# A change to a kernel

A Trainium2 kernel in raw Bass. Each change is traced through the code before it is run; then its result is given, and at the end why.

## The inputs

From the reference program:

~~~python
kernel_name = 'mk_prb_d2_jaxref_r8_78e25d'
~~~

The reference program's inputs, by name, type and shape:

~~~text
L0_attn_x: float32 [8, 256, 256]
L0_attn_Wq: float32 [256, 256]
L0_attn_Wk: float32 [256, 256]
L0_attn_Wv: float32 [256, 256]
L0_attn_Wo: float32 [256, 256]
L0_ffn_gate_w: float32 [8, 256]
L0_ffn_shared_wg: float32 [352, 256]
L0_ffn_shared_wu: float32 [352, 256]
L0_ffn_shared_wd: float32 [256, 352]
L0_ffn_exp_wg: float32 [8, 176, 256]
L0_ffn_exp_wu: float32 [8, 176, 256]
L0_ffn_exp_wd: float32 [8, 256, 176]
L1_attn_W_d_q: float32 [85, 256]
L1_attn_b_d_q: float32 [85]
L1_attn_q_norm_g: float32 [85]
L1_attn_q_norm_b: float32 [85]
L1_attn_W_u_q: float32 [256, 85]
L1_attn_b_u_q: float32 [256]
L1_attn_W_d_kv: float32 [136, 256]
L1_attn_b_d_kv: float32 [136]
L1_attn_kv_norm_g: float32 [128]
L1_attn_kv_norm_b: float32 [128]
L1_attn_W_u_kv: float32 [384, 128]
L1_attn_b_u_kv: float32 [384]
L1_attn_W_o: float32 [256, 256]
L1_attn_b_o: float32 [256]
L1_ffn_gate_W_packed: int32 [2048, 128]
L1_ffn_gate_scales: float32 [2048, 8]
L1_ffn_up_W_packed: int32 [2048, 128]
L1_ffn_up_scales: float32 [2048, 8]
L1_ffn_down_W_packed: int32 [256, 1024]
L1_ffn_down_scales: float32 [256, 64]
~~~

## The kernel

This version passes the check below. Parts that the changes do not touch are left out, as marked.

~~~python
from contextlib import ExitStack
import concourse.bass as bass
from concourse import mybir
F32 = mybir.dt.float32
F32R = mybir.dt.float32r
BF16 = mybir.dt.bfloat16
F16 = mybir.dt.float16
I32 = mybir.dt.int32
U16 = mybir.dt.uint16
ALU = mybir.AluOpType
ACT = mybir.ActivationFunctionType
AX = mybir.AxisListType
P = 128
D = 256
KD = D // P
BATCHES, SEQ = 8, 256
TOKENS = BATCHES * SEQ
NT = 512
G = TOKENS // NT
EPS = 1e-5
E_FF, N_EXP, SH_FF = 176, 8, 352
XT = N_EXP * E_FF // P
ST = 3
ST_M = [128, 128, SH_FF - 256]
T0 = ST + XT
LN_AT = 5
ROUTE_SCALE = 2.5
DENOM = float(D) ** 0.5 / SEQ
MLP = 2048
T1 = MLP // P
H, DH, DN, DR = 16, 16, 8, 8
D_Q, D_KV = D // 3, D // 2
C_W = D_Q + D_KV + DR
SCALE = float(DH) ** -0.5
SLOT = 6 * DH
MASKED = -1e30
O_QKVO = 0
O_SG = 4 * KD * D
O_SU = O_SG + KD * SH_FF
O_SD = O_SU + KD * SH_FF
O_EG = O_SD + ST * D
O_EU = O_EG + KD * XT * P
O_ED = O_EU + KD * XT * P
W0_COLS = O_ED + XT * D
PIECES0 = [(o + i * w // 2, o + (i + 1) * w // 2) for o, w in (
    (0, O_SG), (O_SG, O_EG - O_SG), (O_EG, O_EU - O_EG), (O_EU, O_ED - O_EU), (O_ED, W0_COLS - O_ED)) for i in range(2)]
O_G4 = 0
O_U4 = KD * MLP
O_D4 = 2 * KD * MLP
A_DN = 0
A_UQ = A_DN + KD * 256
A_UKV = A_UQ + D
A_O = A_UKV + D + H * DN
WA_COLS = A_O + KD * D
STAGE = max(b - a for a, b in PIECES0)
SEL_PIECE = len(PIECES0)
QW = 512
NQ = 3 * MLP // QW
Q0 = T0
HB = 3
def transformer_blocks(nc, xT, w0, gateT, wa, biasc, biasq, biaskv, lng, bo, ones_c, sel_c, selm_c, ident_c, identb_c,
                       mask_c, rot_c, tie_c, q4, s4, x1s, w4s, out):
    ctx = ExitStack()
    with ctx:
        def sb(name, shape, dt, where=ctx):
            return where.enter_context(nc.sbuf_tensor(name, shape, dt))
        def sem(name):
            return ctx.enter_context(nc.semaphore(name))
        wh = sb("wh", [P, W0_COLS], F32R)
        wl = sb("wl", [P, W0_COLS], F32R)
        ah = sb("ah", [P, WA_COLS], F32R)
        al = sb("al", [P, WA_COLS], F32R)
        x = sb("x", [P, 2, KD, NT], F32)
        ones = sb("ones", [P, P], F32)
        epsb = sb("epsb", [P, 1], F32)
        identf = sb("identf", [P, P], F32)
        xc = sb("xc", [P, KD, NT], F32)
        sq = sb("sq", [P, KD, NT], F32)
        std = sb("std", [P, NT], F32)
        rstd = std
        xh = sb("xh", [P, KD, NT], F32R)
        xl = sb("xl", [P, KD, NT], F32R)
        act = sb("act", [P, 2, NT], F32)
        hf = sb("hf", [P, 2, NT], F32)
        hh = sb("hh", [P, HB, NT], F32R)
        hl = sb("hl", [P, HB, NT], F32R)
        c0 = ExitStack()
        cs = ExitStack()
        stage = sb("stage", [P, 2, STAGE], F32, cs)
        cs.close()
        words = sb("words", [P, QW], I32, c0)
        fbits = sb("fbits", [P, QW], I32, c0)
        sbits = sb("sbits", [P, QW], I32, c0)
        gval = sb("gval", [P, 2, QW], F32, c0)
        scl = sb("scl", [P, QW], F32, c0)
        wf = sb("wf", [P, QW], F32, c0)
        w4h = sb("w4h", [P, QW], F32R, c0)
        w4l = sb("w4l", [P, QW], F32R, c0)
        sel = sb("sel", [P, XT * P], F32R, c0)
        gw = sb("gw", [P, 2, KD, N_EXP], F32R, c0)
        gwf = sb("gwf", [P, KD, N_EXP], F32, c0)
        vs = sb("vs", [P, 2, NT], F32, c0)
        vhh = sb("vhh", [P, KD, NT], F32R, c0)
        vhl = sb("vhl", [P, KD, NT], F32R, c0)
        sig = sb("sig", [N_EXP, NT], F32, c0)
        sc = sb("sc", [P, 4, N_EXP], F32, c0)
        gt = sb("gt", [P, 4, N_EXP, N_EXP], F32, c0)
        ge = sb("ge", [P, 4, N_EXP, N_EXP], F32, c0)
        unit = sb("unit", [P, SEQ], F32, c0)
        tie = sb("tie", [P, N_EXP, N_EXP], F32, c0)
        rank = sb("rank", [P, 4, N_EXP], F32, c0)
        rw = sb("rw", [P, 4, N_EXP], F32, c0)
        rsum = sb("rsum", [P, 4], F32, c0)
        rrec = sb("rrec", [P, 4], F32, c0)
        rwn = sb("rwn", [P, 4, N_EXP], F32, c0)
        wT = sb("wT", [P, NT], F32R, c0)
        kv0 = sq
        kvt = vs
        vfl = hf
        c0.close()
        c1 = ctx
        bc = sb("bc", [P, C_W], F32, c1)
        bq = sb("bq", [P, D], F32, c1)
        bkv = sb("bkv", [P, D + H * DN], F32, c1)
        gb = sb("gb", [P, 4], F32, c1)
        bout = sb("bout", [P, KD], F32, c1)
        rot = sb("rot", [P, 2, H, 4], F32, c1)
        ident = sb("ident", [P, P], BF16, c1)
        maskq = sb("maskq", [P, P], BF16, c1)
        maskk = sb("maskk", [P, P], BF16, c1)
        selm = sb("selm", [P, H, P], BF16, c1)
        bst = sb("bst", [P, 4, 6], F32, c1)
        mv = sb("mv", [P, 4, 2], F32, c1)
        cstd = sb("cstd", [P, 4], F32, c1)
        crs = sb("crs", [P, 4], F32, c1)
        rt = sb("rt", [P, 4, 2, H, 4], F32, c1)
        v3 = sb("v3", [P, 2, H, 3, DH + 1], BF16, c1)
        qT = sb("qT", [P, H, SEQ], BF16, c1)
        kT = sb("kT", [P, H, SEQ], BF16, c1)
        mx = sb("mx", [P, 2, H], F32, c1)
        nm = sb("nm", [P, 2, 2, H], BF16, c1)
        mT = sb("mT", [P, SEQ], BF16, c1)
        c2 = ExitStack()
        qs = sb("qs", [P, 2, H, SLOT], BF16, c2)
        ks = sb("ks", [P, 2, H, SLOT], BF16, c2)
        c2.close()
        ph = sb("ph", [P, 6, NT], F16)
        pl = sb("pl", [P, 6, NT], F16)
        flat = lambda t: t[:, :, :].rearrange("p a b -> p (a b)")
        kf = xc[:, 0, :].rearrange("p (t h d) -> p t h d", t=2, h=H)
        vf = xc[:, 1, :].rearrange("p (t h d) -> p t h d", t=2, h=H)
        qf = flat(sq)[:, 0:2 * H * DH].rearrange("p (t h d) -> p t h d", t=2, h=H)
        c = flat(sq)[:, KD * NT - 2 * C_W:].rearrange("p (t n) -> p t n", t=2)
        cn = c
        ctf = std[:, :].rearrange("p (w t) -> p w t", w=2)
        cth, ctl = hh[:, 0:2, SEQ:], hl[:, 0:2, SEQ:]
        yh, yl = hh[:, 0:2, 0:SEQ], hl[:, 0:2, 0:SEQ]
        ex = hf
        y = act[:, 0, :].rearrange("p (i h d) -> p i h d", i=2, h=H)
        ys = act[:, 1, 0:8 * (DH + 1)].rearrange("p (x d) -> p x d", x=8)
        yr = act[:, 1, NT - 8:]
        qbuf = [[qs, qf, qT], [ks, kf, kT]]
        acc = ctx.enter_context(nc.psum_tensor("acc", [P, KD, NT], F32))
        ring = [ctx.enter_context(nc.psum_tensor(f"ring{i}", [P, NT], F32)) for i in range(4)]
        pm = ctx.enter_context(nc.psum_tensor("pm", [P, NT], F32))
        pv = ctx.enter_context(nc.psum_tensor("pv", [P, NT], F32))
        s_x = sem("x_in")
        s_const = sem("constants_in")
        s_stage = [sem(f"weights_in{i}") for i in range(2)]
        s_whi = sem("weights_hi")
        s_wlo = [sem(f"weights_split{i}") for i in range(2)]
        s_gwh = sem("gate_hi")
        s_prep = sem("small_set_up")
        s_mean, s_xc, s_sq, s_var, s_std = map(sem, ("mean", "centred", "squares", "variance", "deviation"))
        s_rstd, s_xn, s_xh, s_xl = map(sem, ("inverse_deviation", "normed", "normed_hi", "normed_split"))
        s_xdone = sem("normed_used")
        s_v, s_k, s_q = map(sem, ("v_product", "k_product", "q_product"))
        s_vs, s_kv, s_scan, s_vh, s_vhh, s_vhl = map(
            sem, ("v_scaled", "kv", "kv_summed", "vhat", "vhat_hi", "vhat_split"))
        s_oproj = sem("vhat_used")
        s_lg, s_sig, s_st, s_rk, s_wt, s_wth, s_wtl = map(
            sem, ("logits", "scores", "scores_turned", "route_steps", "weights_turned", "weights_hi_in",
                  "weights_lo_in"))
        s_gu, s_act, s_wbc, s_h, s_hw, s_hh, s_hl, s_dn = map(
            sem, ("gate_up", "activated", "route_spread", "gated", "routed", "h_hi", "h_split", "h_used"))
        s_res = sem("residual")
        s_out = sem("stored")
        s_words, s_scl, s_bits, s_val, s_sgn, s_w, s_w4h, s_w4l = map(
            sem, ("words_in", "scales_in", "bit_steps", "values", "signs", "w4", "w4_hi", "w4_split"))
        s_w4out, s_w4in = sem("w4_stored"), sem("w4_in")
        s_cps, s_c, s_bn, s_cstd, s_crs, s_cn, s_ctr, s_ct, s_cth, s_ctl = map(
            sem, ("latents", "latents_biased", "latent_stats", "latent_deviation", "latent_inverse",
                  "latents_normed", "latents_turned", "latents_affine", "latents_hi", "latents_split"))
        s_qkv, s_qkvb, s_rope, s_split, s_copy = map(
            sem, ("qkv", "qkv_biased", "rotary_steps", "split_steps", "slots_copied"))
        s_tr, s_evA, s_evD = map(sem, ("slots_turned", "turned_by_act", "turned_by_dve"))
        s_s, s_mx, s_nm, s_mtr, s_mT = map(sem, ("score_bank", "score_max", "max_split", "max_turned", "max_in"))
        s_sT, s_e, s_ph, s_pl, s_y, s_yst, s_yn = map(
            sem, ("score_bank_turned", "exponentials", "probs_hi", "probs_split", "y_bank", "y_steps", "y_normed"))
        s_ytr, s_yh, s_yl, s_ao = map(sem, ("y_turned", "y_hi", "y_split", "y_used"))
        SETUP0, SETUP1 = 4, 3
        def xg(n):
            return x[:, n % 2, :, :]
        def x1_at(g):
            return x1s[:, :, g * NT:(g + 1) * NT]
        pieces = [(w0[:, a:b], wh[:, a:b], wl[:, a:b]) for a, b in PIECES0]
        pieces.append((sel_c, sel[:, :], None))
        pieces += [(wa[:, a:b], ah[:, a:b], al[:, a:b]) for a, b in ((0, WA_COLS // 2), (WA_COLS // 2, WA_COLS))]
        staged = lambda n: stage[:, n % 2, 0:pieces[n][0].shape[1]]
        lo_of = {0: [n for n in range(0, len(pieces), 2) if n != SEL_PIECE], 1: list(range(1, len(pieces), 2))}
        def w0k(off, width, k, a, b):
            return slice(off + k * width + a, off + k * width + b)
        consts = [(ones, ones_c), (identf, ident_c)]
        def w4_at(dst, n, j):
            if n < 8:
                off = (O_G4, O_U4)[n // 4] + j * MLP + (n % 4) * QW
                return dst[:, off:off + QW]
            v = dst[:, O_D4:O_D4 + T1 * D].rearrange("p (c j d) -> p c j d", c=T1 // 2, j=2)
            return v[:, 2 * (n - 8):2 * (n - 8) + 2, j, :]
        block = ctx.enter_context(nc.Block())
        @block.sync
        def _(sp):
            sp.dma_start(xg(0), xT[:, :, 0:NT]).then_inc(s_x, 16)
            for t, src in consts:
                sp.dma_start(t[:, :], src).then_inc(s_const, 16)
            sp.dma_start(gwf[:, :, :], gateT).then_inc(s_const, 16)
            sp.dma_start(tie[:, :, :], tie_c).then_inc(s_const, 16)
            for n, (src, _, _) in enumerate(pieces):
                if n - 2 == SEL_PIECE:
                    sp.wait_ge(s_whi, SEL_PIECE + 1)
                elif n >= 2:
                    sp.wait_ge(s_wlo[n % 2], lo_of[n % 2].index(n - 2) + 1)
                sp.dma_start(staged(n), src).then_inc(s_stage[n % 2], 16)
                if n == 1:
                    sp.wait_ge(s_x, 16)
                    sp.dma_start(xg(1), xT[:, :, NT:2 * NT]).then_inc(s_x, 16)
            for i in range(2):
                sp.wait_ge(s_wlo[i], len(lo_of[i]))
            for k in range(2 * NQ + 2):
                if k % 2 == 0 and k < 2 * NQ:
                    if k:
                        sp.wait_ge(s_bits, 3 * k)
                    sp.dma_start(words[:, :], q4[:, k // 2, :]).then_inc(s_words, 16)
                if k >= 2:
                    sp.wait_ge(s_w4l, k - 1)
                    for i, part in enumerate((w4h, w4l)):
                        sp.dma_start(w4_at(w4s[i], (k - 2) // 2, k % 2), part[:, :].bitcast(F32)).then_inc(s_w4out, 16)
                if k % 2 == 0 and k < 2 * NQ:
                    if k:
                        sp.wait_ge(s_w, k)
                    sp.dma_start(scl[:, :], s4[:, k // 2, :]).then_inc(s_scl, 16)
            sp.wait_ge(s_w4out, 64 * NQ)
            def w4_load(a, b):
                for i, dst in enumerate((wh, wl)):
                    sp.dma_start(dst[:, a:b].bitcast(F32), w4s[i][:, a:b]).then_inc(s_w4in, 16)
            sp.wait_ge(s_oproj, G)
            w4_load(0, O_SG)
            sp.wait_ge(s_res, G)
            for t, src in ((bc[:, :], biasc.partition_broadcast(P)), (bq[:, :], biasq.partition_broadcast(P)),
                           (bkv[:, :], biaskv.partition_broadcast(P)), (gb[:, :], lng), (bout[:, :], bo),
                           (rot[:, :, :, :], rot_c), (ident[:, :], identb_c.bitcast(BF16)),
                           (maskq[:, :], mask_c[0].bitcast(BF16)), (maskk[:, :], mask_c[1].bitcast(BF16)),
                           (selm[:, :, :], selm_c.bitcast(BF16))):
                sp.dma_start(t, src).then_inc(s_const, 16)
            sp.dma_start(x1_at(G - 1), xg(G - 1)).then_inc(s_out, 16)
            sp.wait_ge(s_dn, T0 * G)
            w4_load(O_SG, 3 * KD * MLP)
            for n in range(G, 2 * G + 1):
                if n > G:
                    sp.wait_ge(s_res, n)
                    sp.dma_start(out[:, :, (n - 1 - G) * NT:(n - G) * NT], xg(n - 1)).then_inc(s_out, 16)
                sp.wait_ge(s_out, 16 * n)
                if n + 1 < 2 * G:
                    sp.dma_start(xg(n + 1), x1_at(n + 1 - G)).then_inc(s_x, 16)
        @block.tensor
        def _(pe):
            def prod(o, lo_hi_w, x_hi, x_lo, first, last):
                w_hi, w_lo = lo_hi_w
                pe.matmul(o, w_hi, x_hi, start=first, stop=False, skip_group_check=True)
                pe.matmul(o, w_lo, x_hi, start=False, stop=False, skip_group_check=True)
                return pe.matmul(o, w_hi, x_lo, start=False, stop=last, skip_group_check=True)
            def ln_mean(n):
                pe.wait_ge(s_x, 16 * (n + 1))
                for k in range(KD):
                    mm = pe.matmul(pm[:, :], ones[:, :], xg(n)[:, k, :], start=k == 0, stop=k == KD - 1)
                mm.then_inc(s_mean, 1)
            def ln_var(n):
                pe.wait_ge(s_sq, n + 1)
                for k in range(KD):
                    mm = pe.matmul(pm[:, :], ones[:, :], sq[:, k, :], start=k == 0, stop=k == KD - 1)
                mm.then_inc(s_var, 1)
            def normed(n):
                pe.wait_ge(s_xl, n + 1)
                pe.wait_ge(s_xh, n + 1)
            def w(off, width, k, a, b):
                s = w0k(off, width, k, a, b)
                return wh[:, s], wl[:, s]
            def down(tile_no, off, kt, rows, last):
                pe.wait_ge(s_hl, tile_no + 1)
                b = tile_no % HB
                for m in range(KD):
                    s = w0k(off, D, kt, m * P, (m + 1) * P)
                    mm = prod(acc[:, m, :], (wh[0:rows, s], wl[0:rows, s]), hh[0:rows, b, :], hl[0:rows, b, :],
                              False, last)
                mm.then_inc(s_dn, 1)
# ... lines 306 to 372 left out
                def down0(u):
                    down(g * T0 + u, O_SD if u < ST else O_ED, u if u < ST else u - ST, ST_M[u] if u < ST else P,
                         u == T0 - 1)
# ... lines 376 to 394 left out
            for g in range(G):
                normed(G + g)
                for hb in range(2):
# ... lines 398 to 467 left out
                    def probs(hg, nb=nb):
                        for part in range(3):
                            f = 3 * hg + part
                            if f >= 4:
                                pe.wait_ge(s_e, 12 * nb + f - 3)
                            elif f == 0:
                                pe.wait_ge(s_mx, 12 * nb + 12)
                            kt = 0 if part < 2 else 1
                            heads = range(4 * hg + 2 * part, 4 * hg + 2 * part + 2) if kt == 0 else \
                                range(4 * hg, 4 * hg + 4)
                            width = SEQ - kt * P
# ... lines 479 to 519 left out
                    pe.wait_ge(s_yl, nb + 1)
                    if hb == 0:
                        pe.wait_ge(s_res, G + g)
                    for m in range(KD):
                        for k in range(KD):
                            s = w0k(A_O, D, k, m * P, (m + 1) * P)
                            mm = prod(acc[:, m, hb * SEQ:(hb + 1) * SEQ], (ah[:, s], al[:, s]), yh[:, k, :],
                                      yl[:, k, :], hb == 0 and k == 0, False)
                    mm.then_inc(s_ao, 1)
                def gate_up1(t):
                    n = T0 * G + g * T1 + t
                    if t >= 2:
                        pe.wait_ge(s_h, n - 1)
                    else:
                        pe.wait_ge(s_e, 24 * (g + 1))
                    for o, off in ((2 * (t % 2), O_G4), (2 * (t % 2) + 1, O_U4)):
                        for k in range(KD):
                            mm = prod(ring[o][:, :], w(off, MLP, k, t * P, (t + 1) * P), xh[:, k, :], xl[:, k, :],
                                      k == 0, k == KD - 1)
                    mm.then_inc(s_gu, 1)
                if g == 0:
                    pe.wait_ge(s_w4in, 64)
                for t in range(T1):
                    gate_up1(t)
                    if t >= 2:
                        down(T0 * G + g * T1 + t - 2, O_D4, t - 2, P, False)
                    if g < G - 1 and t == LN_AT:
                        ln_mean(G + g + 1)
                    if g < G - 1 and t == LN_AT + 3:
                        ln_var(G + g + 1)
                for t in (T1 - 2, T1 - 1):
                    down(T0 * G + g * T1 + t, O_D4, t, P, t == T1 - 1)
        @block.scalar
        def _(a):
            def ln_square(n):
                a.wait_ge(s_xc, n + 1)
                a.activation(sq[:, :, :], xc[:, :, :], ACT.Square).then_inc(s_sq, 1)
            def ln_std(n):
                a.wait_ge(s_var, n + 1)
                a.activation(std[:, :], pm[:, :], ACT.Sqrt, bias=epsb[:, :]).then_inc(s_std, 1)
            def ln_hi(n):
                a.wait_ge(s_xn, n + 1)
                if n >= 1:
                    a.wait_ge(s_gu, T0 * n if n <= G else T0 * G + T1 * (n - G))
                a.activation(xh[:, :, :], xc[:, :, :], ACT.Copy).then_inc(s_xh, 1)
            def weights(*which):
                for n in which:
                    a.wait_ge(s_stage[n % 2], 16 * (n // 2 + 1))
                    a.activation(pieces[n][1], staged(n), ACT.Copy).then_inc(s_whi, 1)
            def dequant(k):
                if 2 <= k < 2 * NQ + 2:
                    a.wait_ge(s_w, k - 1)
                    if k >= 3:
                        a.wait_ge(s_w4out, 32 * (k - 2))
                    a.activation(w4h[:, :], wf[:, :], ACT.Copy).then_inc(s_w4h, 1)
                if 0 <= k < 2 * NQ:
                    a.wait_ge(s_bits, 3 * (k + 1))
                    a.activation(gval[:, k % 2, :], fbits[:, :].bitcast(F32), ACT.Copy, bias=-1.0,
                                 scale=8.0).then_inc(s_val, 1)
            def activate(n, g_t, rows, func):
                a.wait_ge(s_gu, n + 1)
                if n >= 2:
                    a.wait_ge(s_h, n - 1)
                a.activation(act[0:rows, n % 2, :], ring[2 * (g_t % 2)][0:rows, :], func).then_inc(s_act, 1)
            def split_h(n, rows, routed):
                if routed is None:
                    a.wait_ge(s_h, n + 1)
                else:
                    a.wait_ge(s_hw, routed + 1)
                if n >= HB:
                    a.wait_ge(s_dn, n - HB + 1)
                a.activation(hh[0:rows, n % HB, :], hf[0:rows, n % 2, :], ACT.Copy).then_inc(s_hh, 1)
            weights(0)
            ln_square(0)
            weights(1)
            a.wait_ge(s_const, 64)
            a.activation(gw[:, 0, :, :], gwf[:, :, :], ACT.Copy).then_inc(s_gwh, 1)
            a.wait_ge(s_prep, SETUP0)
            ln_std(0)
            ln_hi(0)
            for g in range(G):
                if g == 0:
                    weights(2)
                for m in range(KD):
                    a.wait_ge(s_v, 2 * g + m + 1)
                    a.activation(vs[:, m, :], ring[(0, 3)[m]][:, :], ACT.Copy, scale=DENOM).then_inc(s_vs, 1)
                    if g == 0 and m == 0:
                        weights(3)
                if g >= 1:
                    a.wait_ge(s_res, g)
                    a.dma_start(x1_at(g - 1), xg(g - 1)).then_inc(s_out, 16)
                if g == 0:
                    weights(4)
                a.wait_ge(s_lg, g + 1)
                a.activation(sig[:, :], pm[0:N_EXP, :], ACT.Sigmoid).then_inc(s_sig, 1)
                for m in range(KD):
                    a.wait_ge(s_vh, 2 * g + m + 1)
                    if g >= 1 and m == 0:
                        a.wait_ge(s_oproj, g)
                    a.activation(vhh[:, m, :], vfl[:, m, :], ACT.Copy).then_inc(s_vhh, 1)
                if g == 0:
                    weights(5, 6)
                a.wait_ge(s_wt, g + 1)
                if g >= 1:
                    a.wait_ge(s_wbc, XT * g)
                a.activation(wT[0:N_EXP, :], pm[0:N_EXP, :], ACT.Copy).then_inc(s_wth, 1)
                if g >= 1:
                    a.wait_ge(s_out, 16 * g)
# ... lines 628 to 643 left out
            for g in range(G):
                for hb in range(2):
                    nb = 2 * g + hb
                    a.wait_ge(s_bn, 8 * (nb + 1))
                    a.activation(cstd[:, :], mv[:, :, 1], ACT.Sqrt, bias=epsb[:, :]).then_inc(s_cstd, 1)
                    for which in range(2):
                        a.wait_ge(s_ct, 2 * nb + which + 1)
                        rows = (D_Q, P)[which]
                        a.activation(cth[0:rows, which, :], ctf[0:rows, which, :], ACT.Copy).then_inc(s_cth, 1)
                    for f in range(0, 8, 2):
                        a.wait_ge(s_tr, 8 * nb + f + 1)
                        a.activation(qbuf[f // 4][2][0:SLOT, 4 * (f % 4):4 * (f % 4) + 4, :].rearrange("p h t -> p (h t)"),
                                     ring[f % 4][0:SLOT, :].bitcast(BF16), ACT.Copy).then_inc(s_evA, 1)
                    a.wait_ge(s_mtr, nb + 1)
                    a.activation(mT[0:2 * H, :], pm[:, :].bitcast(BF16)[0:2 * H, 0:SEQ], ACT.Copy).then_inc(s_mT, 1)
                    for f in range(12):
                        n = 12 * nb + f
                        a.wait_ge(s_sT, n + 1)
                        if f == 0 and hb == 0:
                            a.wait_ge(s_hl, T0 * G + T1 * g)
                        if n >= 2:
                            a.wait_ge(s_ph, n - 1)
                            a.wait_ge(s_pl, n - 1)
                        a.activation(ex[:, n % 2, :], ring[f % 4][:, :], ACT.Exp, scale=SCALE).then_inc(s_e, 1)
                    a.wait_ge(s_ytr, nb + 1)
                    if nb >= 1:
                        a.wait_ge(s_ao, nb)
                    a.activation(yh[:, :, :], pm[:, :].rearrange("p (k t) -> p k t", k=KD), ACT.Copy).then_inc(s_yh, 1)
                for t in range(T1):
                    n = T0 * G + g * T1 + t
                    activate(n, t, P, ACT.Gelu_apprx_tanh)
                    if t >= 1:
                        split_h(n - 1, P, None)
                    if g < G - 1 and t == LN_AT + 2:
                        ln_square(G + g + 1)
                    if g < G - 1 and t == LN_AT + 4:
                        ln_std(G + g + 1)
                split_h(T0 * G + g * T1 + T1 - 1, P, None)
                if g < G - 1:
                    ln_hi(G + g + 1)
        @block.gpsimd
        def _(pool):
            def low(dst, src, hi):
                return pool.tensor_tensor(dst, src, hi.bitcast(F32), ALU.subtract)
            def split_h(n, rows):
                pool.wait_ge(s_hh, n + 1)
                low(hl[0:rows, n % HB, :], hf[0:rows, n % 2, :], hh[0:rows, n % HB, :]).then_inc(s_hl, 1)
            def weights(*which):
                for n in which:
                    pool.wait_ge(s_whi, n + 1)
                    low(pieces[n][2], staged(n), pieces[n][1]).then_inc(s_wlo[1], 1)
            def dequant(k):
                if 2 <= k < 2 * NQ + 2:
                    pool.wait_ge(s_w4h, k - 1)
                    low(w4l[:, :], wf[:, :], w4h[:, :]).then_inc(s_w4l, 1)
                if 1 <= k < 2 * NQ + 1:
                    pool.wait_ge(s_sgn, 2 * k)
                    pool.wait_ge(s_scl, 16 * ((k - 1) // 2 + 1))
                    if k >= 2:
                        pool.wait_ge(s_w4l, k - 1)
                    pool.tensor_tensor(wf[:, :], gval[:, (k - 1) % 2, :], scl[:, :], ALU.mult).then_inc(s_w, 1)
            weights(1, 3, 5, 7)
            for g in range(G):
                for t in range(T0):
                    split_h(g * T0 + t, ST_M[t] if t < ST else P)
                    if g == 0 and t < 2:
                        weights((9, SEL_PIECE + 1)[t])
                    dequant(g * T0 + t - Q0)
            pool.wait_ge(s_prep, SETUP0 + SETUP1)
            for g in range(G):
                for hb in range(2):
                    nb = 2 * g + hb
                    for step, t, a0, b0 in ((1, qs, 0, 1), (2, ks, 0, 2), (1, qs, 0, 4), (2, ks, 0, 5), (7, qs, 2, 3),
                                            (8, ks, 1, 3)):
                        pool.wait_ge(s_split, 12 * nb + step)
                        pool.tensor_copy(t[:, :, :, b0 * DH:(b0 + 1) * DH],
                                         t[:, :, :, a0 * DH:(a0 + 1) * DH]).then_inc(s_copy, 1)
                    for f in range(12):
                        n = 12 * nb + f
                        slot = 3 * (f // 3 % 2) + f % 3
                        pool.wait_ge(s_ph, n + 1)
                        pool.tensor_tensor(pl[:, slot, :], ex[:, n % 2, :], ph[:, slot, :],
                                           ALU.subtract).then_inc(s_pl, 1)
                for t in range(T1):
                    split_h(T0 * G + g * T1 + t, P)
        @block.vector
        def _(v):
            def sub(dst, src, hi):
                return v.tensor_tensor(dst, src, hi.bitcast(F32), ALU.subtract)
            def ln_centre(n):
                v.wait_ge(s_x, 16 * (n + 1))
                v.wait_ge(s_mean, n + 1)
                mean = pm[:, :].unsqueeze(1).to_broadcast([P, KD, NT])
                v.tensor_tensor(xc[:, :, :], xg(n), mean, ALU.subtract).then_inc(s_xc, 1)
            def ln_scale(n):
                v.wait_ge(s_std, n + 1)
                v.reciprocal(rstd[:, :], std[:, :]).then_inc(s_rstd, 1)
                v.wait_ge(s_rstd, n + 1)
                v.tensor_tensor(xc[:, :, :], xc[:, :, :], rstd[:, :].unsqueeze(1).to_broadcast([P, KD, NT]),
                                ALU.mult).then_inc(s_xn, 1)
            def ln_lo(n):
                v.wait_ge(s_xh, n + 1)
                sub(xl[:, :, :], xc[:, :, :], xh[:, :, :]).then_inc(s_xl, 1)
            def weights(*which):
                for n in which:
                    v.wait_ge(s_whi, n + 1)
                    sub(pieces[n][2], staged(n), pieces[n][1]).then_inc(s_wlo[0], 1)
            u32 = mybir.dt.uint32
            def dequant(k):
                if 1 <= k < 2 * NQ + 1:
                    v.wait_ge(s_val, k)
                    val = gval[:, (k - 1) % 2, :]
                    v.scalar_tensor_tensor(out=val, in0=fbits[:, :].bitcast(F32), scalar=4.0, in1=val, op0=ALU.mult,
                                           op1=ALU.min).then_inc(s_sgn, 1)
                    v.wait_ge(s_sgn, 2 * k - 1)
                    v.tensor_tensor(val.bitcast(u32), val.bitcast(u32), sbits[:, :].bitcast(u32),
                                    ALU.bitwise_or).then_inc(s_sgn, 1)
                if 0 <= k < 2 * NQ:
                    j = k % 2
                    v.wait_ge(s_words, 16 * (k // 2 + 1))
                    if k:
                        v.wait_ge(s_sgn, 2 * k)
                    w32, f32 = words[:, :].bitcast(u32), fbits[:, :].bitcast(u32)
                    v.tensor_scalar(f32, w32, 22 - 4 * j, 7 << 22, ALU.logical_shift_left,
                                    ALU.bitwise_and).then_inc(s_bits, 1)
                    v.tensor_scalar(sbits[:, :].bitcast(u32), w32, 28 - 4 * j, 1 << 31, ALU.logical_shift_left,
                                    ALU.bitwise_and).then_inc(s_bits, 1)
                    v.wait_ge(s_bits, 3 * k + 2)
                    v.tensor_scalar(f32, f32, 124 << 23, None, ALU.bitwise_or).then_inc(s_bits, 1)
            def gated(n, t, rows):
                v.wait_ge(s_act, n + 1)
                if n >= 2:
                    v.wait_ge(s_hl, n - 1)
                v.tensor_tensor(hf[0:rows, n % 2, :], act[0:rows, n % 2, :], ring[2 * (t % 2) + 1][0:rows, :],
                                ALU.mult).then_inc(s_h, 1)
# ... lines 779 to 813 left out
                r = 11 * g
                v.wait_ge(s_st, g + 1)
                v.tensor_copy(sc[:, :, :].rearrange("p t e -> p (t e)"), pv[:, 0:4 * N_EXP]).then_inc(s_rk, 1)
                v.wait_ge(s_rk, r + 1)
                other = sc[:, :, :].unsqueeze(2).to_broadcast([P, 4, N_EXP, N_EXP])
                own = sc[:, :, :].unsqueeze(3).to_broadcast([P, 4, N_EXP, N_EXP])
                v.tensor_tensor(gt[:, :, :, :], other, own, ALU.is_gt).then_inc(s_rk, 1)
                v.tensor_tensor(ge[:, :, :, :], other, own, ALU.is_ge).then_inc(s_rk, 1)
                v.wait_ge(s_rk, r + 3)
                v.tensor_tensor(ge[:, :, :, :], ge[:, :, :, :],
                                tie[:, :, :].unsqueeze(1).to_broadcast([P, 4, N_EXP, N_EXP]),
                                ALU.mult).then_inc(s_rk, 1)
                v.wait_ge(s_rk, r + 4)
                v.tensor_tensor(gt[:, :, :, :], gt[:, :, :, :], ge[:, :, :, :], ALU.max).then_inc(s_rk, 1)
                v.wait_ge(s_rk, r + 5)
                v.tensor_reduce(rank[:, :, :], gt[:, :, :, :], AX.X, ALU.add).then_inc(s_rk, 1)
                v.wait_ge(s_rk, r + 6)
                v.scalar_tensor_tensor(out=rw[:, :, :], in0=rank[:, :, :], scalar=1.5, in1=sc[:, :, :],
                                       op0=ALU.is_lt, op1=ALU.mult).then_inc(s_rk, 1)
                v.wait_ge(s_rk, r + 7)
                v.tensor_reduce(rsum[:, :], rw[:, :, :], AX.X, ALU.add).then_inc(s_rk, 1)
                v.wait_ge(s_rk, r + 8)
                v.tensor_scalar(rsum[:, :], rsum[:, :], 1e-20, None, ALU.add).then_inc(s_rk, 1)
                v.wait_ge(s_rk, r + 9)
                v.reciprocal(rrec[:, :], rsum[:, :]).then_inc(s_rk, 1)
                v.wait_ge(s_rk, r + 10)
                v.scalar_tensor_tensor(out=rwn[:, :, :], in0=rw[:, :, :], scalar=ROUTE_SCALE,
                                       in1=rrec[:, :].unsqueeze(2).to_broadcast([P, 4, N_EXP]),
                                       op0=ALU.mult, op1=ALU.mult).then_inc(s_rk, 1)
                if g == 0:
                    weights(6)
                v.wait_ge(s_wth, g + 1)
                sub(wT[32:32 + N_EXP, :], pm[0:N_EXP, :], wT[0:N_EXP, :]).then_inc(s_wtl, 1)
                for t in range(T0):
                    n = g * T0 + t
                    gated(n, t, ST_M[t] if t < ST else P)
                    if g == 0 and t in (0, 2):
                        weights(8 if t == 0 else SEL_PIECE + 2)
                    if t >= ST:
                        e = g * XT + t - ST
                        v.wait_ge(s_h, n + 1)
                        v.wait_ge(s_wbc, e + 1)
                        v.tensor_tensor(hf[:, n % 2, :], hf[:, n % 2, :], pv[:, :], ALU.mult).then_inc(s_hw, 1)
                    dequant(n - Q0)
                    if t == LN_AT + 1:
                        ln_centre(g + 1)
                    if t == LN_AT + 5:
                        ln_scale(g + 1)
                ln_lo(g + 1)
                v.wait_ge(s_dn, T0 * (g + 1))
                v.tensor_tensor(xg(g), xg(g), acc[:, :, :], ALU.add).then_inc(s_res, 1)
            v.wait_ge(s_res, G)
            v.wait_ge(s_w4out, 64 * NQ)
            v.memset(v3[:, :, :, :, DH:], 0.0).then_inc(s_prep, 1)
            v.wait_ge(s_prep, SETUP0 + 1)
            v.memset(v3[:, :, :, 0, DH:], 1.0).then_inc(s_prep, 1)
            v.memset(mT[:, :], 0.0).then_inc(s_prep, 1)
            v.wait_ge(s_prep, SETUP0 + SETUP1)
            v.wait_ge(s_const, 16 * 14)
            for g in range(G):
                for hb in range(2):
                    nb = 2 * g + hb
                    for t in range(2):
                        v.wait_ge(s_cps, 2 * nb + t + 1)
                        v.tensor_tensor(c[:, t, :], ring[t][:, 0:C_W], bc[:, :], ALU.add).then_inc(s_c, 1)
                    v.wait_ge(s_c, 2 * nb + 2)
                    seg = (slice(0, D_Q), slice(D_Q, D_Q + D_KV))
                    for t in range(2):
                        for w in range(2):
                            v.bn_stats(bst[:, 2 * t + w, :], c[:, t, seg[w]]).then_inc(s_bn, 1)
                    v.wait_ge(s_bn, 8 * nb + 4)
                    for i in range(4):
                        v.bn_aggr(mv[:, i, :], bst[:, i, :]).then_inc(s_bn, 1)
                    v.wait_ge(s_cstd, nb + 1)
                    v.wait_ge(s_bn, 8 * nb + 8)
                    v.reciprocal(crs[:, :], cstd[:, :]).then_inc(s_crs, 1)
                    v.wait_ge(s_crs, nb + 1)
                    for t in range(2):
                        for w in range(2):
                            i = 2 * t + w
                            v.tensor_scalar(cn[:, t, seg[w]], c[:, t, seg[w]], mv[:, i, 0:1], crs[:, i:i + 1],
                                            ALU.subtract, ALU.mult).then_inc(s_cn, 1)
                    v.wait_ge(s_ctr, nb + 1)
                    for w, rows in ((0, D_Q), (1, P)):
                        v.tensor_scalar(ctf[0:rows, w, :], pm[0:rows, w * SEQ:(w + 1) * SEQ], gb[0:rows, 2 * w:2 * w + 1],
                                        gb[0:rows, 2 * w + 1:2 * w + 2], ALU.mult, ALU.add).then_inc(s_ct, 1)
                    for w, rows in ((0, D_Q), (1, P)):
                        v.wait_ge(s_cth, 2 * nb + w + 1)
                        sub(ctl[0:rows, w, :], ctf[0:rows, w, :], cth[0:rows, w, :]).then_inc(s_ctl, 1)
                    for t in range(2):
                        v.wait_ge(s_qkv, 2 * nb + t + 1)
                        heads = lambda ap: ap.rearrange("p (h d) -> p h d", h=H)
                        kvp, kvb = heads(ring[2 + t][:, 0:D + H * DN]), heads(bkv[:, :])
                        v.tensor_tensor(qf[:, t, :, :], heads(ring[t][:, 0:D]), heads(bq[:, :]),
                                        ALU.add).then_inc(s_qkvb, 1)
                        v.tensor_tensor(kf[:, t, :, 0:DN], kvp[:, :, 0:DN], kvb[:, :, 0:DN], ALU.add).then_inc(s_qkvb, 1)
                        v.tensor_tensor(vf[:, t, :, :], kvp[:, :, DN:], kvb[:, :, DN:], ALU.add).then_inc(s_qkvb, 1)
                    v.wait_ge(s_qkvb, 6 * (nb + 1))
                    x1, x2 = qf[:, :, :, DN:DN + 4], qf[:, :, :, DN + 4:]
                    cos, sin = (rot[:, i, :, :].unsqueeze(1).to_broadcast([P, 2, H, 4]) for i in range(2))
                    for i, (xx, tt) in enumerate(((x1, cos), (x2, sin), (x1, sin), (x2, cos))):
                        v.tensor_tensor(rt[:, i, :, :, :], xx, tt, ALU.mult).then_inc(s_rope, 1)
                    v.wait_ge(s_rope, 7 * nb + 4)
                    v.tensor_tensor(x1, rt[:, 0, :, :, :], rt[:, 1, :, :, :], ALU.add).then_inc(s_rope, 1)
                    v.tensor_tensor(x2, rt[:, 3, :, :, :], rt[:, 2, :, :, :], ALU.subtract).then_inc(s_rope, 1)
# ... lines 919 to 955 left out
                    def probs(hg, nb=nb):
                        for part in range(3):
                            n = 12 * nb + 3 * hg + part
                            v.wait_ge(s_e, n + 1)
                            if hg >= 2:
                                v.wait_ge(s_y, 4 * nb + hg - 1)
                            v.tensor_copy(ph[:, 3 * (hg % 2) + part, :], ex[:, n % 2, :]).then_inc(s_ph, 1)
                    def normalize(hg, nb=nb):
                        n = 4 * nb + hg
# ... lines 965 to 1000 left out
def _layouts(i):
# ... lines 1002 to 1005 left out
    def rows2(w):
        return w.reshape(P, KD, -1)
    def tiles(w, n):
        full = np.zeros((n * P, w.shape[1]), f)
        full[:w.shape[0]] = w
        return full.reshape(n, P, -1).transpose(1, 0, 2)
# ... lines 1012 to 1027 left out
    order = np.array([2 * ((t // 2) * P + p) + t % 2 for t in range(T1) for p in range(P)])
    up = lambda w: w[order].T.reshape(P, 4, QW)
    down = a["L1_ffn_down_W_packed"].T[:, perm].reshape(8, P, D).transpose(1, 0, 2).reshape(P, 4, QW)
    q4 = np.concatenate([up(a["L1_ffn_gate_W_packed"]), up(a["L1_ffn_up_W_packed"]), down], 1)
    ups = lambda w: np.repeat(w[order].T, 16, 0).reshape(P, 4, QW)
    downs = np.repeat(a["L1_ffn_down_scales"].T[:, perm], 16, 0).reshape(8, P, D).transpose(1, 0, 2).reshape(P, 4, QW)
    s4 = np.concatenate([ups(a["L1_ffn_gate_scales"]), ups(a["L1_ffn_up_scales"]), downs], 1)
    bf16 = lambda c: (c.view(np.uint32) >> 16).astype(np.uint16)
# ... lines 1036 to 1055 left out
def kernel(**inputs):
# ... lines 1057 to 1061 left out
    for name, a in _layouts(inputs).items():
        a = np.ascontiguousarray(a)
        arrays[name] = a
        args[name] = nc.dram_tensor(name, a.shape, mybir.dt.from_np(a.dtype), kind="ExternalInput").ap()
    args["out"] = nc.dram_tensor("out", (P, KD, TOKENS), F32, kind="ExternalOutput").ap()
    args["x1s"] = nc.dram_tensor("x1s", (P, KD, TOKENS), F32, kind="Internal").ap()
    args["w4s"] = nc.dram_tensor("w4s", (2, P, 3 * KD * MLP), F32, kind="Internal").ap()
# ... lines 1069 to 1073 left out
~~~

## The check

Each version is built for the chip and then run in the instruction-level simulator with its race detector on. The run must end, and the outputs must be finite and agree with the reference within bounds. A version can fail by a data race, a semaphore race, a deadlock, NaN or inf, wrong values, a read of memory that it has not written, or a refusal by the build. The simulator fills memory that was never written with NaN and refuses most reads of bytes that still belong to an earlier tile.

## Change 1, to the kernel above

~~~diff
--- before.py
+++ after.py
@@ -94,8 +94,8 @@
         gval = sb("gval", [P, 2, QW], F32, c0)
         scl = sb("scl", [P, QW], F32, c0)
         wf = sb("wf", [P, QW], F32, c0)
-        w4h = sb("w4h", [P, QW], F32R, c0)
-        w4l = sb("w4l", [P, QW], F32R, c0)
+        w4h = sb("w4h", [P, 2, QW], F32R, c0)
+        w4l = sb("w4l", [P, 2, QW], F32R, c0)
         sel = sb("sel", [P, XT * P], F32R, c0)
         gw = sb("gw", [P, 2, KD, N_EXP], F32R, c0)
         gwf = sb("gwf", [P, KD, N_EXP], F32, c0)
@@ -187,7 +187,7 @@
         s_out = sem("stored")
         s_words, s_scl, s_bits, s_val, s_sgn, s_w, s_w4h, s_w4l = map(
             sem, ("words_in", "scales_in", "bit_steps", "values", "signs", "w4", "w4_hi", "w4_split"))
-        s_w4out, s_w4in = sem("w4_stored"), sem("w4_in")
+        s_w4out, s_w4in = [sem(f"w4_stored{i}") for i in range(2)], sem("w4_in")
         s_cps, s_c, s_bn, s_cstd, s_crs, s_cn, s_ctr, s_ct, s_cth, s_ctl = map(
             sem, ("latents", "latents_biased", "latent_stats", "latent_deviation", "latent_inverse",
                   "latents_normed", "latents_turned", "latents_affine", "latents_hi", "latents_split"))
@@ -244,12 +244,14 @@
                 if k >= 2:
                     sp.wait_ge(s_w4l, k - 1)
                     for i, part in enumerate((w4h, w4l)):
-                        sp.dma_start(w4_at(w4s[i], (k - 2) // 2, k % 2), part[:, :].bitcast(F32)).then_inc(s_w4out, 16)
+                        sp.dma_start(w4_at(w4s[i], (k - 2) // 2, k % 2), part[:, k % 2, :].bitcast(F32)).then_inc(
+                            s_w4out[k % 2], 16)
                 if k % 2 == 0 and k < 2 * NQ:
                     if k:
                         sp.wait_ge(s_w, k)
                     sp.dma_start(scl[:, :], s4[:, k // 2, :]).then_inc(s_scl, 16)
-            sp.wait_ge(s_w4out, 64 * NQ)
+            for i in range(2):
+                sp.wait_ge(s_w4out[i], 32 * NQ)
             def w4_load(a, b):
                 for i, dst in enumerate((wh, wl)):
                     sp.dma_start(dst[:, a:b].bitcast(F32), w4s[i][:, a:b]).then_inc(s_w4in, 16)
@@ -569,9 +571,9 @@
             def dequant(k):
                 if 2 <= k < 2 * NQ + 2:
                     a.wait_ge(s_w, k - 1)
-                    if k >= 3:
-                        a.wait_ge(s_w4out, 32 * (k - 2))
-                    a.activation(w4h[:, :], wf[:, :], ACT.Copy).then_inc(s_w4h, 1)
+                    if k >= 4:
+                        a.wait_ge(s_w4out[k % 2], 32 * (k // 2 - 1))
+                    a.activation(w4h[:, k % 2, :], wf[:, :], ACT.Copy).then_inc(s_w4h, 1)
                 if 0 <= k < 2 * NQ:
                     a.wait_ge(s_bits, 3 * (k + 1))
                     a.activation(gval[:, k % 2, :], fbits[:, :].bitcast(F32), ACT.Copy, bias=-1.0,
@@ -695,7 +697,7 @@
             def dequant(k):
                 if 2 <= k < 2 * NQ + 2:
                     pool.wait_ge(s_w4h, k - 1)
-                    low(w4l[:, :], wf[:, :], w4h[:, :]).then_inc(s_w4l, 1)
+                    low(w4l[:, k % 2, :], wf[:, :], w4h[:, k % 2, :]).then_inc(s_w4l, 1)
                 if 1 <= k < 2 * NQ + 1:
                     pool.wait_ge(s_sgn, 2 * k)
                     pool.wait_ge(s_scl, 16 * ((k - 1) // 2 + 1))
@@ -863,7 +865,8 @@
                 v.wait_ge(s_dn, T0 * (g + 1))
                 v.tensor_tensor(xg(g), xg(g), acc[:, :, :], ALU.add).then_inc(s_res, 1)
             v.wait_ge(s_res, G)
-            v.wait_ge(s_w4out, 64 * NQ)
+            for i in range(2):
+                v.wait_ge(s_w4out[i], 32 * NQ)
             v.memset(v3[:, :, :, :, DH:], 0.0).then_inc(s_prep, 1)
             v.wait_ge(s_prep, SETUP0 + 1)
             v.memset(v3[:, :, :, 0, DH:], 1.0).then_inc(s_prep, 1)
~~~

### Trace

1. Hunks in order.
- `w4h` and `w4l` become `[P, 2, QW]` F32R, which moves every later c0 buffer.
- `s_w4out` becomes a list of two semaphores. `s_w4in` stays single.
- SP: the stores read `part[:, k % 2, :]` and increment `s_w4out[k % 2]`. The final wait is 32 * NQ on each.
- ACT `dequant`: the wait starts at k >= 4 on `s_w4out[k % 2]` for 32 * (k // 2 - 1), and the write goes to `w4h[:, k % 2, :]`.
- Pool `dequant`: `low` uses half k % 2 of both buffers.
- DVE, before the `v3` memsets: it waits for 32 * NQ on both semaphores.

2. Does it fit? Constants first: O_SG = 2048, O_SU = 2752, O_SD = 3456, O_EG = 4224, O_EU = 7040, O_ED = 9856, W0_COLS = 12672, WA_COLS = 1664. Bytes per partition:
- wh, wl: 2 x 50688 = 101376.
- ah, al: 2 x 6656, giving 114688.
- x 8192, giving 122880.
- ones 512, epsb 4, identf 512, giving 123908.
- xc 4096, sq 4096, std 2048, giving 134148.
- xh, xl 8192, giving 142340.
- act, hf 8192, giving 150532.
- hh, hl 12288, giving 162820.

c0 after the change:
- words, fbits, sbits 6144; gval 4096; scl 2048; wf 2048: 14336.
- w4h, w4l 8192: 22528.
- sel 5632: 28160.
- gw 128, gwf 64: 28352.
- vs, vhh, vhl 12288: 40640.
- sig 2048, sc 128, gt and ge 2048, unit 1024, tie 256: 46144.
- rank, rw 256, rsum and rrec 32, rwn 128, wT 2048: 48608.

The peak is 162820 + 48608 = 211428. The Trainium skill's SBUF page gives 224 KiB minus a 16 KiB descriptor scratch, about 208 KiB = 212992. That leaves about 1,400 bytes. Rounding epsb, rsum and rrec up to 32 bytes adds 60. It fits, but narrowly, and any further reserve of the builder is unseen. The c1 side is about 31.5 KB plus 12288 and does not change.

3. Does the `stage` alias reach a moved buffer? STAGE = 1408 columns, so stage covers c0 bytes 0 to 11264: words, fbits, sbits, gval and part of scl. All these precede w4h and keep their places. The moved buffers, including the early-loaded gwf and tie, stay clear of stage.

4. Which c1 tensors now lie over moved c0 buffers? In c1, bc through selm end near 8844, rt near 11052, v3 near 14316 (up to about 84 more with rounding). qT then runs to about 22500, kT to about 30700, and mT is near 30956 to 31468.
- v3 may touch the start of w4h[.,0]. DVE waits for both store semaphores first, and each store follows `sp.wait_ge(s_w4l, k - 1)`, so Pool's reads are complete too.
- mT now lies on `vs` instead of `vhh`. The memset comes after `v.wait_ge(s_res, G)`, and the last group's v, kv, output projection and routing precede that residual.
- kT lies on sel, gw, gwf and vs. ACT and DVE write it after `s_tr`, which PE raises after its last use of sel in group 3.
- SP's constants land on bytes 0 to about 8844, as before, after `s_res` reaches G.

No moved buffer is live when its new overlay is written.

5. Are the counts right? NQ = 3 * 2048 / 512 = 12, and k runs from 0 to 25. Stores happen for k = 2..25: twelve even, twelve odd, two DMAs each. Each semaphore reaches 12 x 32 = 384 = 32 * NQ. SP's and DVE's final waits are therefore met exactly when all 48 stores have landed. In DVE's program they come after all dequant steps: n - Q0 reaches 25 at n = 39, in group 2.

6. Half reuse, first trips.
- k=2: ACT waits `s_w` >= 1 and writes w4h half 0. Pool waits `s_w4h` >= 1 and writes w4l half 0. SP waits `s_w4l` >= 1, reads half 0 and raises s_w4out[0] to 32.
- k=3: the same on half 1 with no store wait. Nothing has used half 1. The k=2 store may still be reading half 0, which is disjoint.
- k=4: ACT waits s_w4out[0] >= 32 * (2 - 1) = 32, both k=2 stores, then overwrites half 0.
- k=5: s_w4out[1] >= 32, the k=3 stores.

Middle, k=14: s_w4out[0] >= 192, the stores k = 2, 4, ..., 12, six pairs. Last, k=25: s_w4out[1] >= 352, the stores k = 3, ..., 23, eleven pairs. Each threshold is every increment that can exist by then.

7. Could a wait be met by the wrong increments? The skill's DMA page warns that two in-flight DMAs on one semaphore can fill each other's count. At ACT's k=4 wait, the k=4 stores are not yet issued, since SP needs `s_w4l` >= 3, which Pool raises only after ACT's k=4 write. So s_w4out[0] holds only k=2's pair, and 32 needs both in full. The k=3 pair counts on the other semaphore. Per-parity semaphores keep each threshold unambiguous.

8. Pool's w4l write at k=4 has no store wait of its own. It waits `s_w4h` >= 3, raised by ACT after ACT's wait for both the h and l stores of k=2. That orders the write after the DMA's read of w4l half 0.

9. wf is still single. Pool writes it at k after `pool.wait_ge(s_w4l, k - 1)`, that is, after its own `low` at k, which waited for ACT's read through `s_w4h`. ACT's next read waits `s_w`. The second halves do not loosen this.

10. DRAM: pairs k and k+1 may now be in flight together. For n < 8, j separates them by MLP = 2048 columns, or n by 512. For n >= 8, j chooses alternate 256-column chunks: interleaved, but no byte shared. SP's load of w4s follows both final waits.

11. Deadlock? ACT at k needs only stores k-2, issued by SP in its pass k-2. That pass needs `s_w4l` >= k-3, already produced, and, if even, `s_w` >= k-2, from Pool's pass k-2. SP's pass k-1 then waits on Pool pass k-1, which depends on nothing newer. The wait is looser than before, so no cycle appears.

12. Operands: `part[:, k % 2, :]` is [P, 512] contiguous, the same shape as the old `part[:, :]`, including against the 3-D target for n >= 8. ACT writes SBUF F32R, and Pool touches SBUF only. One extra semaphore leaves the total under the 256 on the core, of which some are reserved. Lines 628 to 643 and 779 to 813 are not printed, so a stray use of `s_w4out` there cannot be excluded.

13. Weighing: the riskiest new access is ACT's overwrite of `w4h[:, k % 2, :]` beside stores in flight, closed by `a.wait_ge(s_w4out[k % 2], 32 * (k // 2 - 1))`. The remaining doubt is the space margin of about 1.3 KB. The forecast is a pass.

Verdict before the run: it passes the check (chance of passing: 88 in 100).

### Result

The version passed the check.

## Why change 1 passed

A near version failed with a semaphore race:

~~~text
SemaphoreRace: Activation (I-6808) waits for semaphore $154 w4_stored >= 704, which can be met by SP (I-195) (incremented it to 688), SP (I-196) (incremented it to 704) and also by SP (I-198) (incremented it to 720), SP (I-199) (incremented it to 736): on hardware the wait may pass after either.
~~~

From that version to this one:

~~~diff
--- before.py
+++ after.py
@@ -188,5 +188,5 @@
         s_words, s_scl, s_bits, s_val, s_sgn, s_w, s_w4h, s_w4l = map(
             sem, ("words_in", "scales_in", "bit_steps", "values", "signs", "w4", "w4_hi", "w4_split"))
-        s_w4out, s_w4in = sem("w4_stored"), sem("w4_in")
+        s_w4out, s_w4in = [sem(f"w4_stored{i}") for i in range(2)], sem("w4_in")
         s_cps, s_c, s_bn, s_cstd, s_crs, s_cn, s_ctr, s_ct, s_cth, s_ctl = map(
             sem, ("latents", "latents_biased", "latent_stats", "latent_deviation", "latent_inverse",
@@ -245,10 +245,12 @@
                     sp.wait_ge(s_w4l, k - 1)
                     for i, part in enumerate((w4h, w4l)):
-                        sp.dma_start(w4_at(w4s[i], (k - 2) // 2, k % 2), part[:, k % 2, :].bitcast(F32)).then_inc(s_w4out, 16)
+                        sp.dma_start(w4_at(w4s[i], (k - 2) // 2, k % 2), part[:, k % 2, :].bitcast(F32)).then_inc(
+                            s_w4out[k % 2], 16)
                 if k % 2 == 0 and k < 2 * NQ:
                     if k:
                         sp.wait_ge(s_w, k)
                     sp.dma_start(scl[:, :], s4[:, k // 2, :]).then_inc(s_scl, 16)
-            sp.wait_ge(s_w4out, 64 * NQ)
+            for i in range(2):
+                sp.wait_ge(s_w4out[i], 32 * NQ)
             def w4_load(a, b):
                 for i, dst in enumerate((wh, wl)):
@@ -571,5 +573,5 @@
                     a.wait_ge(s_w, k - 1)
                     if k >= 4:
-                        a.wait_ge(s_w4out, 32 * (k - 3))
+                        a.wait_ge(s_w4out[k % 2], 32 * (k // 2 - 1))
                     a.activation(w4h[:, k % 2, :], wf[:, :], ACT.Copy).then_inc(s_w4h, 1)
                 if 0 <= k < 2 * NQ:
@@ -864,5 +866,6 @@
                 v.tensor_tensor(xg(g), xg(g), acc[:, :, :], ALU.add).then_inc(s_res, 1)
             v.wait_ge(s_res, G)
-            v.wait_ge(s_w4out, 64 * NQ)
+            for i in range(2):
+                v.wait_ge(s_w4out[i], 32 * NQ)
             v.memset(v3[:, :, :, :, DH:], 0.0).then_inc(s_prep, 1)
             v.wait_ge(s_prep, SETUP0 + 1)
~~~

The easiest place to break is ACT's overwrite of a `w4h` half whose store may still be reading it.

`a.wait_ge(s_w4out[k % 2], 32 * (k // 2 - 1))` keeps it right. At k=25 it asks for 352 on semaphore 1, which is exactly the eleven store pairs k=3, 5, ..., 23. The k=25 pair cannot be issued before Pool's `low` at k=25, which follows this write. The k=24 pair counts on semaphore 0.

The near version had the same two halves but one semaphore and `32 * (k - 3)`. At k=25 that is 704, the value quoted in the message. The increments to 688 and 704 are the k=23 pair, and those to 720 and 736 the k=24 pair. SP may issue k=24's stores before ACT passes its k=25 wait, so their partial completions could fill the count while a k=23 store still reads half 1.

The rule is in the message and in the Trainium skill's DMA page: two DMAs in flight on one semaphore make an intermediate count ambiguous when the increments left out are ordered neither after the wait nor after the counted ones. A semaphore for each in-flight slot avoids that. The original single-buffer kernel was protected by `32 * (k - 2)`, which covered every store issued by then.

The trace in hindsight. The forecast was right. Steps 6 and 7 decided it; 32, 192, 352 and 384 recount correctly, and step 7 names the hazard that the near version's message reports.

Two steps are incomplete. Step 4 names no overlay for `qT`, about 14316 to 22508, which covers nearly all of `w4h` and `w4l` (14336 to 22528), nor for `mx`, `nm`, `qs`, `ks`, `ph` and `pl` over the moved buffers. Step 11 omits SP's `s_bits` wait for 3 * k, which precedes the stores of an even pass; DVE's pass k - 1 supplies it, so no cycle arises. Step 10's "or n by 512" is loose: from an odd k to the next, both j and n change, so inside the gate or up part the two targets lie 1536 columns apart; its conclusion that no byte is shared stands.

Step 4's account of PE's last uses rests on left-out lines. The result settles the narrow margin in step 2 and step 12's doubt about a stray use of `s_w4out`, for this build and simulator; a chip run is not run.

To carry over. When a buffer filled for DMA stores is split into two halves so that the stores of both can be in flight, check that every increment that a half's reuse wait leaves out is ordered after that wait or after the increments it counts. A semaphore for each half, with a wait that equals every increment that can have been issued on it by then, gives this.
